# A change to a kernel

A Trainium2 kernel in Tile for eight cores. Each change is traced through the code before it is run; then its result is given, and at the end why.

## The inputs

From the reference program:

~~~python
kernel_name = 'mk_rec_standalone_d1_rec_r8_5ce131'
_drawn_inputs = setup_float32
def setup_float32(seed: int=0):
    np.random.seed(seed)
    _w = jnp.asarray
    def _rec_inputs():
        import jax
        import jax.numpy as jnp
        _rk = jax.random.key(0)
        r_inputs = -0.00171016 + 1.00035 * jax.random.normal(jax.random.fold_in(_rk, 1), (512, 40, 32), jnp.float32)
        return r_inputs
    r_inputs = _rec_inputs()
    def _L0_rec_setup():
        import jax, jax.numpy as jnp
        import numpy as np
        B, F0, K = (256, 40, 32)
        CIN_SIZE = [200, 200]
        def _cin(inputs, params):
            Bb, F0_, Kk = inputs.shape
            res = inputs
            outs = []
            for wq, wk, wv, cw in params:
                x0_wk = inputs * wk
                x0_wv = inputs * wv
                xi_wq = res * wq
                phi = jnp.einsum('bfk,bgk->bkfg', x0_wk, xi_wq)
                alpha = jax.nn.softmax(phi, axis=2)
                x = alpha * jnp.transpose(x0_wv, (0, 2, 1))[:, :, :, None]
                x = x.reshape(Bb, Kk, -1)
                out = jnp.einsum('bkc,cj->bjk', x, cw[0])
                outs.append(out)
                res = out
            cat = jnp.concatenate(outs, axis=1)
            return cat.sum(axis=-1)
        key = jax.random.key(0)
        ks = jax.random.split(key, 1 + 4 * len(CIN_SIZE))
        field_num = [F0] + CIN_SIZE
        d = {'inputs': jax.random.normal(ks[0], (B, F0, K), dtype=jnp.float32)}
        for i in range(len(CIN_SIZE)):
            d[f'wq{i}'] = jax.random.normal(ks[1 + 4 * i], (1, field_num[i], K), dtype=jnp.float32) * 0.05
            d[f'wk{i}'] = jax.random.normal(ks[2 + 4 * i], (1, F0, K), dtype=jnp.float32) * 0.05
            d[f'wv{i}'] = jax.random.normal(ks[3 + 4 * i], (1, F0, K), dtype=jnp.float32) * 0.05
            lim = (6.0 / (F0 * field_num[i] + field_num[i + 1])) ** 0.5
            d[f'cw{i}'] = jax.random.uniform(ks[4 + 4 * i], (1, F0 * field_num[i], field_num[i + 1]), minval=-lim, maxval=lim, dtype=jnp.float32)
        return d
    _L0_rec_all = _L0_rec_setup()
    _L0_rec_in = {k: v for k, v in _L0_rec_all.items() if k in ('wq0', 'wk0', 'wv0', 'cw0', 'wq1', 'wk1', 'wv1', 'cw1')}
    del _L0_rec_all
    return {'r_inputs': r_inputs, 'L0_rec_wq0': _L0_rec_in['wq0'], 'L0_rec_wk0': _L0_rec_in['wk0'], 'L0_rec_wv0': _L0_rec_in['wv0'], 'L0_rec_cw0': _L0_rec_in['cw0'], 'L0_rec_wq1': _L0_rec_in['wq1'], 'L0_rec_wk1': _L0_rec_in['wk1'], 'L0_rec_wv1': _L0_rec_in['wv1'], 'L0_rec_cw1': _L0_rec_in['cw1']}
def setup_float32(seed=0):
    import zlib
    import numpy as np
    out = dict(_drawn_inputs(seed))
    spreads = {}
    factors = {'L0_rec_wq0': 8.0, 'L0_rec_wk0': 8.0, 'L0_rec_wq1': 64.0, 'L0_rec_wk1': 64.0}
    for name, (base, spread) in spreads.items():
        noise = np.random.default_rng([zlib.crc32(name.encode()), seed]).standard_normal(out[name].shape)
        drawn = base * np.exp(spread * noise) if base else spread * noise
        out[name] = jnp.asarray(drawn.astype(out[name].dtype))
    for name, factor in factors.items():
        out[name] = (out[name] * factor).astype(out[name].dtype)
    return out
def setup_inputs():
    return {k: jnp.asarray(v).astype(jnp.bfloat16) for k, v in setup_float32(0).items()}
~~~

## The kernel

This version passes the check below.

~~~python
import numpy as np
import concourse.bass as bass
import concourse.tile as tile
from concourse import mybir
BF = mybir.dt.bfloat16
F32 = mybir.dt.float32
AF = mybir.ActivationFunctionType
OP = mybir.AluOpType
AX = mybir.AxisListType
def input_shard_spec():
    return {"r_inputs": (("core_a", "core_b", "hbm"), None, None)}
def _consts():
    p = np.arange(128)
    kk = np.arange(16)
    c32 = np.arange(32)
    c16 = np.arange(16)
    cols = {}
    cols["I"] = np.eye(128)
    cols["mkk"] = np.repeat((p[:, None] % 16 == kk[None, :]), 10, axis=1)
    cols["mk16"] = (p[:, None] % 16 == kk[None, :])
    cols["m8"] = (np.arange(40)[None, :] % 8 == p[:, None] // 16)
    cols["SA"] = (p[:, None] % 32 == p[None, :] % 32)
    cols["SB"] = (p[:, None] % 8 == p[None, :] % 8)
    cols["SC"] = (p[:, None] % 8 == p[None, :] % 8) & (p[:, None] < 96)
    for u in range(2):
        cols[f"dK{u}"] = (c32[None, :] == u * 16 + p[:, None] % 16)
    for b2 in range(2):
        cols[f"sb{b2}"] = (c16[None, :] == (p[:, None] % 8) * 2 + b2)
    cols["Z"] = np.zeros((128, 32))
    names, arrs, off = {}, [], 0
    for n, a in cols.items():
        names[n] = (off, a.shape[1])
        arrs.append(a.astype(np.float32))
        off += a.shape[1]
    tb = np.concatenate(arrs, axis=1)
    f = {}
    f["mfj"] = (p[:, None] // 32 == np.arange(4)[None, :])
    f["sgn"] = np.where((p[:, None] // 16) % 2 == 1, -1.0, 1.0)
    f["sC"] = (p[:, None] % 32 == c16[None, :])
    fn, fa, off = {}, [], 0
    for n, a in f.items():
        fn[n] = (off, a.shape[1])
        fa.append(a.astype(np.float32))
        off += a.shape[1]
    return names, tb, fn, np.concatenate(fa, axis=1)
def kernel(tc, ins, outs):
    nc = tc.nc
    import contextlib
    import ml_dtypes
    V, S, T, G = nc.vector, nc.scalar, nc.tensor, nc.gpsimd
    Q = nc.sync
    x = ins["r_inputs"]
    out = outs[0]
    cn, ctab, fn, ftab = _consts()
    ctab_d = nc.inline_tensor(ctab.astype(ml_dtypes.bfloat16), name="ctab")
    ftab_d = nc.inline_tensor(ftab, name="ftab")
    def v(t, off, *dims, p0=0, pn=None):
        base = t[:]
        ps, pc = base.ap[0]
        pn = pc - p0 if pn is None else pn
        return bass.AP(base.tensor, base.offset + p0 * ps + off, [[ps, pn]] + [list(q) for q in dims])
    def d(t, off, *dims):
        base = t[:]
        return bass.AP(base.tensor, base.offset + off, [list(q) for q in dims])
    with contextlib.ExitStack() as es:
        P = lambda name, bufs, **kw: es.enter_context(tc.tile_pool(name=name, bufs=bufs, **kw))
        cp = P("cp", 1)
        hp = P("hp", 2)
        qp = P("qp", 2)
        ep = P("ep", 1)
        dp = P("dp", 1, space=bass.MemoryType.DRAM)
        big = P("big", 3, space=bass.MemoryType.PSUM)
        pa = P("pa", 1, space=bass.MemoryType.PSUM)
        pb = P("pb", 1, space=bass.MemoryType.PSUM)
        par = {"n": 0, "both": True}
        def bank():
            par["n"] += 1
            if par["both"] and par["n"] % 2:
                return pa.tile([128, 512], F32, name="pa")
            return pb.tile([128, 512], F32, name="pb")
        S.preload_act_table_set("natural_log_exp_and_others")
        ct = cp.tile([128, ctab.shape[1]], BF, name="ct")
        ft = cp.tile([128, ftab.shape[1]], F32, name="ft")
        xn = cp.tile([80, 32, 32], BF, name="xn")
        wn = cp.tile([80, 5, 32], BF, name="wn")
        wqn = cp.tile([100, 2, 32], BF, name="wqn")
        def C(n, p0=0, pn=128):
            o, w = cn[n]
            return ct[p0:p0 + pn, o:o + w]
        def CB(n, *dims):
            a = C(n)
            return bass.AP(a.tensor, a.offset, [list(a.ap[0])] + [list(q) for q in dims])
        def F(n, j=0, w=1):
            o, _ = fn[n]
            return ft[:, o + j:o + j + w]
        Q.dma_start(out=xn[:, 0:8, :], in_=d(x, 0, [32, 80], [2560, 8], [1, 32]))
        S.dma_start(out=ct[:], in_=ctab_d[:])
        Q.dma_start(out=wn[0:40, 0, :], in_=ins["L0_rec_wk0"][0, :, :])
        S.dma_start(out=ft[:], in_=ftab_d[:])
        Q.dma_start(out=wn[0:40, 1, :], in_=ins["L0_rec_wq0"][0, :, :])
        S.dma_start(out=wn[0:40, 3, :], in_=ins["L0_rec_wk1"][0, :, :])
        for b2 in range(2):
            Q.dma_start(out=wn[b2 * 40:b2 * 40 + 40, 2, :], in_=ins["L0_rec_wv0"][0, :, :])
        S.dma_start(out=wn[0:40, 4, :], in_=ins["L0_rec_wv1"][0, :, :])
        Q.dma_start(out=xn[:, 8:32, :], in_=d(x, 16 * 1280, [32, 80], [2560, 24], [1, 32]))
        S.dma_start(out=wqn[:], in_=d(ins["L0_rec_wq1"], 0, [32, 100], [3200, 2], [1, 32]))
        cw0a = cp.tile([128, 10, 200], BF, name="cw0a")
        cw0b = cp.tile([128, 3, 200], BF, name="cw0b")
        cw1a = cp.tile([128, 50, 200], BF, name="cw1a")
        cw1b = cp.tile([80, 20, 200], BF, name="cw1b")
        vsel = [cp.tile([128, 8, 192], BF, name=f"vsel{i}") for i in range(2)]
        dB = cp.tile([128, 32 * 160], BF, name="dB")
        qba = cp.tile([128, 32, 4, 32], BF, name="qba")
        qbb = cp.tile([128, 32, 4, 8], BF, name="qbb")
        mine = cp.tile([128, 400], BF, name="mine")
        G.memset(cw0b[96:128, :, :], 0.0)
        C0 = (0, 3, 6, 7)
        cw0 = ins["L0_rec_cw0"]
        cw1 = ins["L0_rec_cw1"]
        for fj in range(4):
            G.dma_start(out=v(cw0a, 0, [200, 10], [1, 200], p0=32 * fj, pn=32),
                        in_=d(cw0, fj * 80000, [200, 32], [8000, 10], [1, 200]))
        Bd = dp.tile([8, 40, 200], BF, name="Bd")
        G.dma_start(out=d(Bd, 0, [200, 40], [8000, 8], [1, 200]), in_=d(cw0, 6400, [8000, 40], [200, 8], [1, 200]))
        for c in range(4):
            o, n = (0, 600) if c < 3 else (400, 200)
            G.dma_start(out=v(cw0b, o, [1, n], p0=32 * c, pn=32),
                        in_=d(Bd, C0[c] * 200 + o, [2000, 4], [8000, 8], [1, n]))
        for t in vsel:
            G.memset(t[:], 0.0)
        G.memset(mine[:], 0.0)
        Vd = dp.tile([4, 4, 40, 128], BF, name="Vd")
        Wd = dp.tile([4, 4, 4, 4, 384], BF, name="Wd")
        Qd = [dp.tile([8, 128, 200], BF, name=f"Qd{h}") for h in range(4)]
        Rd = [dp.tile([128, 200], BF, name=f"Rd{q}") for q in range(16)]
        Xd = [dp.tile([16, 64, 200], BF, name=f"Xd{h}") for h in range(4)]
        wt = {}
        def weights0():
            wd = hp.tile([40, 4, 2, 8, 16], BF, name="wd", tag="xd", bufs=1)
            V.tensor_copy(v(wd, 0, [128, 4], [16, 8], [1, 16]), v(wn, 0, [16, 4], [0, 8], [1, 16], pn=40))
            V.tensor_copy(v(wd, 512, [128, 4], [16, 8], [1, 16]), v(wn, 96, [16, 4], [0, 8], [1, 16], pn=40))
            wis = bank()
            for wi, w in enumerate((0, 2)):
                for i in range(4):
                    kh, b2 = divmod(i, 2)
                    T.matmul(wis[32 * i:32 * i + 32, wi * 40:wi * 40 + 40], lhsT=v(wd, (w * 2 + kh) * 128, [1, 32]),
                             rhs=C("I", 0, 40)[:, 0:40], start=True, stop=True, skip_group_check=True)
            wks = cp.tile([128, 2, 40], F32, name="wks")
            V.tensor_scalar(wks[:], v(wis, 0, [40, 2], [1, 40]), F("sgn"), None, OP.mult)
            wps = bank()
            for w in (1, 3):
                for kh in range(2):
                    T.matmul(wps[:, (w * 2 + kh) * 40:(w * 2 + kh) * 40 + 40], lhsT=v(wd, (w * 2 + kh) * 128, [1, 128]),
                             rhs=C("I", 0, 40)[:, 0:40], start=True, stop=True)
            wq0s = cp.tile([128, 2, 2, 40], BF, name="wq0s")
            V.tensor_scalar(wq0s[:], v(wps, 80, [40, 2], [0, 2], [1, 40]), F("sgn"), None, OP.mult)
            wv1m = cp.tile([128, 2, 2, 2, 40], BF, name="wv1m")
            for g in range(2):
                V.tensor_tensor(wv1m[:, g], v(wps, 240, [40, 2], [0, 2], [1, 40]), CB("m8", [0, 2], [0, 2], [1, 40]), OP.mult)
            wt.update(wks=wks, wq0s=wq0s, wv1m=wv1m)
        def weights1():
            wqd = hp.tile([100, 2, 2, 16, 8], BF, name="wqd", tag="xd", bufs=1)
            V.tensor_copy(v(wqd, 0, [128, 4], [8, 16], [1, 8]), v(wqn, 0, [16, 4], [1, 16], [0, 8]))
            wqp = bank()
            for gh in range(2):
                for kh in range(2):
                    T.matmul(wqp[:, kh * 200 + gh * 100:kh * 200 + gh * 100 + 100], lhsT=v(wqd, (gh * 2 + kh) * 128, [1, 128]),
                             rhs=C("I", 0, 100)[:, 0:100], start=True, stop=True)
            wq1r = cp.tile([128, 400], BF, name="wq1r")
            V.tensor_copy(wq1r[:], wqp[:, 0:400])
            wt["wq1r"] = wq1r
        st = {}
        def vload(h0, n):
            for h in range(h0, h0 + n):
                vn = hp.tile([80, 2, 16, 8], BF, name="vn")
                V.tensor_tensor(v(vn, 0, [128, 2], [1, 8], [8, 16]), v(xn, h * 256, [16, 2], [32, 8], [1, 16]),
                                v(wn, 64, [16, 2], [0, 8], [1, 16]), OP.mult)
                Q.dma_start(out=d(Vd, h * 20480, [128, 80], [10240, 2], [1, 128]), in_=vn[:])
            for c in range(4):
                Q.dma_start(out=d(Wd, c * 24576 + h0 * 1536, [384, n * 4], [6144, 4], [1, 384]),
                            in_=d(Vd, h0 * 20480 + C0[c] * 128, [5120, n * 4], [1280, 4], [1, 384]))
        def vread(h):
            vxa = hp.tile([128, 4, 10, 128], BF, name="vxa", bufs=1)
            for i in range(4):
                Q.dma_start(out=v(vxa, i * 1280, [1, 1280]), in_=d(Vd, h * 20480 + i * 5120, [1280, 4], [0, 32], [1, 1280]))
            vxb = hp.tile([128, 4, 384], BF, name="vxb", bufs=1)
            Q.dma_start(out=v(vxb, 0, [1, 1536]), in_=d(Wd, h * 1536, [6144, 16], [0, 8], [1, 1536]))
            st["vx", h] = vxa, vxb
        def prep(h):
            wks, wq0s = wt["wks"], wt["wq0s"]
            xd = hp.tile([80, 8, 2, 8, 16], BF, name="xd", tag="xd", bufs=1)
            V.tensor_copy(v(xd, 0, [128, 16], [16, 8], [1, 16]), v(xn, h * 256, [16, 16], [0, 8], [1, 16]))
            xi = bank()
            for g in range(8):
                for i in range(4):
                    kh, b2 = divmod(i, 2)
                    T.matmul(xi[32 * i:32 * i + 32, g * 40:g * 40 + 40], lhsT=v(xd, (g * 2 + kh) * 128, [1, 32]),
                             rhs=C("I", 0, 80)[:, b2 * 40:b2 * 40 + 40], start=True, stop=True, skip_group_check=True)
            xr = hp.tile([128, 32, 40], BF, name="xr", bufs=4)
            q0 = hp.tile([128, 32, 40], BF, name="q0", bufs=1)
            a0s = hp.tile([128, 8, 40], BF, name="a0s", bufs=1)
            a1d = hp.tile([128, 8, 40, 2], BF, name="a1d", bufs=4)
            for l in range(2):
                tmp = hp.tile([128, 8, 40], F32, name="atmp", bufs=1)
                V.tensor_tensor(tmp[:], v(xi, 0, [40, 8], [1, 40]), v(wks, l * 40, [0, 8], [1, 40]), OP.mult)
                mx = hp.tile([128, 8], F32, name="amx", bufs=2)
                V.tensor_reduce(mx[:], tmp[:], AX.X, OP.max)
                if l == 0:
                    V.tensor_tensor(a0s[:], tmp[:], v(mx, 0, [1, 8], [0, 40]), OP.subtract)
                else:
                    V.tensor_tensor(a1d[:], v(tmp, 0, [40, 8], [1, 40], [0, 2]), v(mx, 0, [1, 8], [0, 40], [0, 2]), OP.subtract)
            for u in range(2):
                L = big.tile([128, 2, 512], F32, name="big")
                for w in range(16):
                    g, i = divmod(u * 16 + w, 4)
                    kh, b2 = divmod(i, 2)
                    T.matmul(L[:, w // 8, w % 8 * 40:w % 8 * 40 + 40], lhsT=v(xd, (g * 2 + kh) * 128, [1, 128]),
                             rhs=C("I", 0, 80)[:, b2 * 40:b2 * 40 + 40], start=True, stop=True, skip_group_check=True)
                S.copy(v(xr, u * 640, [320, 2], [1, 320]), v(L, 0, [512, 2], [1, 320]))
                V.tensor_tensor(v(q0, u * 640, [160, 4], [1, 160]), v(xr, u * 640, [160, 4], [1, 160]),
                                v(wq0s, 0, [0, 4], [1, 160]), OP.mult)
            yield
            ab = bank()
            for i in range(4):
                for fj in range(4):
                    T.matmul(ab[32 * fj:32 * fj + 32, i * 80:i * 80 + 80], lhsT=C("I")[:, 32 * i:32 * i + 32],
                             rhs=v(a0s, fj * 10, [40, 8], [1, 10]), start=True, stop=True, skip_group_check=True)
            aB = hp.tile([128, 8, 4, 10], BF, name="aB", bufs=1)
            V.tensor_copy(v(aB, 0, [10, 4], [40, 8], [1, 10]), v(ab, 0, [80, 4], [10, 8], [1, 10]))
            st["xr", h], st["a1d", h] = xr, a1d
            st["e0", h] = (ep.tile([128, 4, 10, 128], BF, name="e0a", bufs=2), ep.tile([128, 4, 3, 128], BF, name="e0b", bufs=2))
            for hh in range(2):
                V.tensor_tensor(v(dB, hh * 2560, [160, 16], [10, 16], [1, 10]), v(aB, hh * 160, [10, 16], [0, 16], [1, 10]),
                                CB("mkk", [0, 16], [10, 16], [1, 10]), OP.mult)
                for fj in range(4):
                    V.tensor_scalar(v(qba, hh * 2048 + fj * 32, [128, 16], [1, 32]), v(q0, hh * 640, [40, 16], [1, 32]),
                                    F("mfj", fj), 0.0, OP.mult, OP.max)
                for fj in range(4):
                    V.tensor_scalar(v(qbb, hh * 512 + fj * 8, [32, 16], [1, 8]), v(q0, hh * 640 + 32, [40, 16], [1, 8]),
                                    F("mfj", fj), 0.0, OP.mult, OP.max)
            yield
        def l0unit(h, hh, u):
            e0a, e0b = st["e0", h]
            L = big.tile([128, 2, 512], F32, name="big")
            if u < 4:
                i = u
                for j in range(2):
                    for w in range(2):
                        blk = (hh * 4 + j * 2 + w) * 4 + i
                        T.matmul(v(L, j * 512 + w, [32, 10], [2, 16]), lhsT=v(qba, blk * 128, [1, 128]),
                                 rhs=v(dB, blk * 160, [1, 10], [10, 16]), start=True, stop=True, skip_group_check=True)
                S.activation(v(e0a, i * 1280 + hh * 4, [2, 2], [8, 160], [1, 2]), v(L, 0, [512, 2], [2, 160], [1, 2]), AF.Exp)
            else:
                for i in range(4):
                    for g in range(4):
                        blk = (hh * 4 + g) * 4 + i
                        for c in range(4):
                            T.matmul(v(L, i * 256 + g, [64, 3], [4, 16], p0=32 * c, pn=32), lhsT=v(qbb, blk * 32, [1, 32]),
                                     rhs=v(dB, blk * 160 + C0[c], [1, 3], [10, 16]), start=True, stop=True, skip_group_check=True)
                S.activation(v(e0b, hh * 4, [384, 4], [8, 48], [1, 4]), v(L, 0, [256, 4], [4, 48], [1, 4]), AF.Exp)
        def l0rest(h):
            e0a, e0b = st["e0", h]
            vxa, vxb = st["vx", h]
            wq1r = wt["wq1r"]
            r0 = hp.tile([128, 2, 512], BF, name="r0", bufs=1)
            for ty in range(2):
                sp = bank()
                nf = 10 if ty == 0 else 3
                for f in range(nf):
                    m = C("SA") if ty == 0 else C("SC" if f < 2 else "SB")
                    src = v(e0a, f * 128, [1280, 4], [1, 128]) if ty == 0 else v(e0b, f * 128, [384, 4], [1, 128])
                    T.matmul(sp[:], lhsT=m, rhs=src, start=(f == 0), stop=(f == nf - 1))
                    if f in (2, 5) and ty == 0:
                        yield
                yield
                S.activation(sp[:], sp[:], AF.Ln)
                S.activation(r0[:, ty, :], sp[:], AF.Exp, scale=-1.0)
            def norm(i):
                V.tensor_tensor(e0a[:, i], e0a[:, i], v(r0, i * 128, [0, 10], [1, 128]), OP.mult)
                V.tensor_tensor(e0a[:, i], e0a[:, i], vxa[:, i], OP.mult)
            for i in range(4):
                norm(i)
                if i == 0:
                    V.tensor_tensor(e0b[:], e0b[:], v(r0, 512, [128, 4], [0, 3], [1, 128]), OP.mult)
                    V.tensor_tensor(e0b[:], e0b[:], v(vxb, 0, [384, 4], [1, 384]), OP.mult)
            yield
            o0 = hp.tile([128, 4, 200], BF, name="o0", bufs=1)
            qs = hp.tile([128, 4, 2, 200], BF, name="qs", bufs=1)
            for i2 in range(2):
                O = bank()
                for w in range(2):
                    i = i2 * 2 + w
                    for n in range(13):
                        l, r = (e0a[:, i, n, :], cw0a[:, n, :]) if n < 10 else (e0b[:, i, n - 10, :], cw0b[:, n - 10, :])
                        T.matmul(O[:, w * 200:w * 200 + 200], lhsT=l, rhs=r, start=(n == 0), stop=(n == 12), skip_group_check=True)
                        if n == 6:
                            yield
                    yield
                V.tensor_copy(o0[:, 2 * i2:2 * i2 + 2, :], v(O, 0, [200, 2], [1, 200]))
                qq = hp.tile([128, 2, 200], BF, name="qq", bufs=1)
                V.tensor_tensor(qq[:], o0[:, 2 * i2:2 * i2 + 2, :], v(wq1r, i2 * 200, [0, 2], [1, 200]), OP.mult)
                V.tensor_scalar(v(qs, i2 * 800, [400, 2], [1, 200]), qq[:], 0.0, None, OP.max)
                V.tensor_scalar(v(qs, i2 * 800 + 200, [400, 2], [1, 200]), qq[:], -1.0, 0.0, OP.mult, OP.max)
            Q.dma_start(out=d(Qd[h], 0, [200, 128], [25600, 8], [1, 200]), in_=v(qs, 0, [200, 8], [1, 200]))
            q1 = hp.tile([128, 8, 200], BF, name="q1")
            Q.dma_start(out=v(q1, 0, [1, 1600]), in_=d(Qd[h], 0, [1600, 128], [1, 1600]))
            st["q1", h] = q1
            yield
            pp = bank()
            for i in range(4):
                T.matmul(pp[32 * h:32 * h + 16, 0:200], lhsT=C(f"sb{i % 2}"), rhs=o0[:, i, :], start=(i == 0), stop=(i == 3))
            V.tensor_copy(mine[32 * h:32 * h + 16, 0:200], pp[32 * h:32 * h + 16, 0:200])
        def l1pre(q):
            h, ql = divmod(q, 4)
            a1d, xr = st["a1d", h], st["xr", h]
            d1 = qp.tile([128, 2, 40, 16], BF, name="d1")
            V.tensor_tensor(v(d1, 0, [16, 80], [2, 8], [1, 2]), v(a1d, ql * 160, [2, 80], [0, 8], [1, 2]),
                            CB("mk16", [0, 80], [2, 8], [1, 2]), OP.mult)
            st["d1", q] = d1
            st["e1", q] = ep.tile([128, 2, 4, 5, 200], BF, name="e1", bufs=3)
        def l1pair(q, n):
            h, ql = divmod(q, 4)
            q1, d1, e1 = st["q1", h], st["d1", q], st["e1", q]
            def lmm(o, g, i, f5):
                T.matmul(o, lhsT=v(d1, g * 640 + f5 * 128, [1, 128], p0=32 * i, pn=32),
                         rhs=v(q1, (ql * 2 + g) * 200, [1, 200], p0=32 * i, pn=32), start=True, stop=True, skip_group_check=True)
            Ls = [big.tile([128, 2, 512], F32, name="big") for _ in range(2)]
            for f in range(2):
                for i in range(4):
                    g, f5 = (n // 2, n % 2 * 2 + f) if n < 4 else (f, 4)
                    lmm(Ls[i // 2][:, i % 2, f * 200:f * 200 + 200], g, i, f5)
            for j in range(2):
                if n < 4:
                    S.activation(v(e1, n // 2 * 4000 + j * 2000 + n % 2 * 400, [1000, 2], [1, 400]),
                                 v(Ls[j], 0, [512, 2], [1, 400]), AF.Exp)
                else:
                    S.activation(v(e1, j * 2000 + 800, [1000, 2], [4000, 2], [1, 200]),
                                 v(Ls[j], 0, [512, 2], [200, 2], [1, 200]), AF.Exp)
        def l1S(q):
            e1 = st["e1", q]
            sp = pa.tile([128, 512], F32, name="pa")
            for f5 in range(5):
                for b2 in range(2):
                    for t in range(4):
                        T.matmul(sp[32 * t:32 * t + 32, 0:200], lhsT=C(f"dK{b2}"),
                                 rhs=v(e1, (t * 2 + b2) * 1000 + f5 * 200, [1, 200]),
                                 start=(f5 == 0 and b2 == 0), stop=(f5 == 4 and b2 == 1), skip_group_check=True)
            st["sp", q] = sp
        def l1r(q):
            sp = st["sp", q]
            S.activation(sp[:, 0:200], sp[:, 0:200], AF.Ln)
            r1 = qp.tile([128, 200], BF, name="r1")
            S.activation(r1[:], sp[:, 0:200], AF.Exp, scale=-1.0)
            Q.dma_start(out=d(Rd[q], 0, [200, 8], [1600, 16], [1, 200]), in_=r1[:])
            rr = qp.tile([128, 8, 200], BF, name="rr")
            Q.dma_start(out=v(rr, 0, [1, 1600]), in_=d(Rd[q], 0, [0, 8], [1600, 16], [1, 1600]))
            st["rr", q] = rr
        def l1norm(q):
            h, ql = divmod(q, 4)
            e1, rr, vs = st["e1", q], st["rr", q], vsel[q % 2]
            V.tensor_tensor(v(vs, 0, [192, 8], [40, 5], [1, 8]), v(st["xr", h], ql * 320, [40, 8], [8, 5], [1, 8]),
                            v(wt["wv1m"], 0, [40, 8], [8, 5], [1, 8]), OP.mult)
            for t in range(4):
                V.tensor_tensor(v(e1, t * 2000, [1000, 2], [200, 5], [1, 200]), v(e1, t * 2000, [1000, 2], [200, 5], [1, 200]),
                                v(rr, t * 400, [200, 2], [0, 5], [1, 200]), OP.mult)
        def l1k(q):
            h, ql = divmod(q, 4)
            e1, vs = st["e1", q], vsel[q % 2]
            kp = pa.tile([128, 512], F32, name="pa")
            for f5 in range(4):
                for kh in range(2):
                    for b in range(4):
                        blk = b // 2 * 4 + kh * 2 + b % 2
                        T.matmul(kp[32 * b:32 * b + 32, 0:200], lhsT=v(vs, blk * 192 + f5 * 32, [1, 32]),
                                 rhs=v(e1, blk * 1000 + f5 * 200, [1, 200]),
                                 start=(f5 == 0 and kh == 0), stop=(f5 == 3 and kh == 1), skip_group_check=True)
            for kh in range(2):
                for b in range(4):
                    blk = b // 2 * 4 + kh * 2 + b % 2
                    T.matmul(kp[32 * b:32 * b + 32, 200:400], lhsT=v(vs, blk * 192 + 160, [1, 32]),
                             rhs=v(e1, blk * 1000 + 800, [1, 200]),
                             start=(kh == 0), stop=(kh == 1), skip_group_check=True)
            xs = qp.tile([128, 2, 200], BF, name="xs")
            V.tensor_copy(xs[:], kp[:, 0:400].rearrange("p (a b) -> p a b", a=2))
            for a in range(2):
                Q.dma_start(out=d(Xd[h], ql * 4 * 12800 + a * 6400, [12800, 4], [1, 6400]), in_=xs[:, a, :])
        def fin(h):
            xa = hp.tile([128, 16, 50], BF, name="xa", bufs=1)
            xb = hp.tile([80, 16, 20], BF, name="xb", bufs=1)
            Q.dma_start(out=v(xa, 0, [50, 16], [1, 50]), in_=d(Xd[h], 0, [50, 128], [12800, 16], [1, 50]))
            Q.dma_start(out=v(xb, 0, [20, 16], [1, 20]), in_=d(Xd[h], 6400, [20, 80], [12800, 16], [1, 20]))
            yield
            fp = bank()
            for i in range(4):
                T.matmul(fp[32 * i:32 * i + 32, 0:200], lhsT=C("Z"), rhs=cw1a[:, 0, :], start=True, stop=False, skip_group_check=True)
            seq = [[("a", c) for c in range(50) if c % 4 == i] + [("b", c) for c in range(20) if c % 4 == i] for i in range(4)]
            for n in range(max(len(s) for s in seq)):
                for i in range(4):
                    if n >= len(seq[i]):
                        continue
                    ty, c = seq[i][n]
                    if ty == "a":
                        lhsT, rhs = v(xa, c, [50, 16]), cw1a[:, c, :]
                    else:
                        lhsT, rhs = v(xb, c, [20, 16]), cw1b[:, c, :]
                    T.matmul(fp[32 * i:32 * i + 16, 0:200], lhsT=lhsT, rhs=rhs, start=False, stop=(n == len(seq[i]) - 1),
                             skip_group_check=True)
                if n % 6 == 5:
                    yield
            yield
            fs = hp.tile([128, 200], F32, name="fs", bufs=1)
            V.tensor_copy(fs[:], fp[:, 0:200])
            f2 = bank()
            T.matmul(f2[32 * h:32 * h + 16, 0:200], lhsT=F("sC", 0, 16), rhs=fs[:], start=True, stop=True)
            V.tensor_copy(mine[32 * h:32 * h + 16, 200:400], f2[32 * h:32 * h + 16, 0:200])
        B = []
        def bstep():
            while B:
                try:
                    next(B[0])
                    return
                except StopIteration:
                    B.pop(0)
        def run(g):
            for _ in g:
                pass
        def units(h):
            return [(h, hh, u) for hh in range(2) for u in range(5)]
        weights0()
        run(prep(0))
        for u in units(0):
            l0unit(*u)
        vload(0, 1)
        vread(0)
        weights1()
        run(l0rest(0))
        run(prep(1))
        for u in units(1):
            l0unit(*u)
        vload(1, 3)
        vread(1)
        G.dma_start(out=v(cw1a, 0, [1, 10000]), in_=d(cw1, 0, [10000, 128], [1, 10000]))
        G.dma_start(out=v(cw1b, 0, [1, 4000]), in_=d(cw1, 32 * 40000, [4000, 80], [1, 4000]))
        r1g = l0rest(1)
        for _ in range(5):
            next(r1g)
        run(prep(2))
        for u in units(2):
            l0unit(*u)
        def late(h):
            vread(h)
            yield from l0rest(h)
        B.extend([r1g, prep(3), late(2), late(3), fin(0), fin(1)])
        with tc.manual_schedule(engines={mybir.EngineType.PE, mybir.EngineType.Activation}):
            par["both"] = False
            us = []
            for q in range(16):
                l1pre(q)
                for s in range(5):
                    l1pair(q, s)
                    if s == 0 and q > 0:
                        l1S(q - 1)
                        if q > 1:
                            l1norm(q - 2)
                    elif s == 3 and q > 1:
                        l1k(q - 2)
                    else:
                        bstep()
                    if s == 1 and q > 0:
                        l1r(q - 1)
                    if us:
                        for _ in range(2):
                            l0unit(*us.pop(0))
                        bstep()
                    if q == 4 and s == 0:
                        us = units(3)
            par["both"] = True
            l1S(15)
            l1norm(14)
            l1r(15)
            l1k(14)
            l1norm(15)
            while B:
                bstep()
            run(fin(2))
            l1k(15)
            run(fin(3))
        every = hp.tile([128, 8, 400], BF, name="every", tag="vxa", bufs=1)
        with tc.collective(replica_groups=[list(range(8))], shared_outs=[every[:]], sems=1) as cc:
            (recv,) = cc.sems
            cc.remote_dma_broadcast_einops(every[:], mine[:], remote_sem=recv, repeat="R p f -> S p R f")
            cc.wait_inc(recv, 16, acquire=[every[:]])
        for h in range(4):
            nc.sync.dma_start(out=d(out, h * 16 * 400, [400, 16], [64 * 400, 8], [1, 400]),
                              in_=v(every, 0, [400, 8], [1, 400], p0=32 * h, pn=16))
~~~

## The check

Each version is built for the chip and then run in the instruction-level simulator with its race detector on. The run must end, and the outputs must be finite and agree with the reference within bounds. A version can fail by a data race, a semaphore race, a deadlock, NaN or inf, wrong values, a read of memory that it has not written, or a refusal by the build. The simulator fills memory that was never written with NaN and refuses most reads of bytes that still belong to an earlier tile. Tile gives a tile its slot at its first write; tiles of one tag take their slots in the order in which the code first writes them, while other ready work may be reordered; a deadlock over slots is found when the kernel is built. The race detector takes semaphore waits and drains, with what follows from them, as order. Queue order serves between TensorE's matmuls and transposes, except in the row-tile case below; on another engine it does not order a compute instruction's write after an earlier compute instruction's read, whatever the distance. It also counts as data races, when nothing orders them, two engines on one PSUM bank and 32-partition quadrant, reads included; two matmuls from different row tiles of one tiling mode into one bank and quadrant; and two Pool instructions in which different Q7 cores both read or both write the same 16 partitions, the cores being counted from each operand's start partition. A wait on an engine's compute instruction covers its earlier compute instructions. Most reads of SBUF or PSUM bytes last written under another tensor's name are refused, padding included.

## Change 1, to the kernel above

~~~diff
--- before.py
+++ after.py
@@ -72,12 +72,13 @@
         big = P("big", 3, space=bass.MemoryType.PSUM)
         pa = P("pa", 1, space=bass.MemoryType.PSUM)
         pb = P("pb", 1, space=bass.MemoryType.PSUM)
-        par = {"n": 0, "both": True}
-        def bank():
-            par["n"] += 1
-            if par["both"] and par["n"] % 2:
-                return pa.tile([128, 512], F32, name="pa")
+        def bankA():
+            return pa.tile([128, 512], F32, name="pa")
+        def bankB():
             return pb.tile([128, 512], F32, name="pb")
+        def bankL():
+            t = big.tile([128, 2, 512], F32, name="big")
+            return t[:, 0, :]
         S.preload_act_table_set("natural_log_exp_and_others")
         ct = cp.tile([128, ctab.shape[1]], BF, name="ct")
         ft = cp.tile([128, ftab.shape[1]], F32, name="ft")
@@ -96,27 +97,30 @@
         Q.dma_start(out=xn[:, 0:8, :], in_=d(x, 0, [32, 80], [2560, 8], [1, 32]))
         S.dma_start(out=ct[:], in_=ctab_d[:])
         Q.dma_start(out=wn[0:40, 0, :], in_=ins["L0_rec_wk0"][0, :, :])
-        S.dma_start(out=ft[:], in_=ftab_d[:])
-        Q.dma_start(out=wn[0:40, 1, :], in_=ins["L0_rec_wq0"][0, :, :])
+        S.dma_start(out=wn[0:40, 1, :], in_=ins["L0_rec_wq0"][0, :, :])
+        Q.dma_start(out=ft[:], in_=ftab_d[:])
         S.dma_start(out=wn[0:40, 3, :], in_=ins["L0_rec_wk1"][0, :, :])
-        for b2 in range(2):
-            Q.dma_start(out=wn[b2 * 40:b2 * 40 + 40, 2, :], in_=ins["L0_rec_wv0"][0, :, :])
+        Q.dma_start(out=wn[0:40, 2, :], in_=ins["L0_rec_wv0"][0, :, :])
         S.dma_start(out=wn[0:40, 4, :], in_=ins["L0_rec_wv1"][0, :, :])
+        Q.dma_start(out=wn[40:80, 2, :], in_=ins["L0_rec_wv0"][0, :, :])
+        S.dma_start(out=wqn[:], in_=d(ins["L0_rec_wq1"], 0, [32, 100], [3200, 2], [1, 32]))
         Q.dma_start(out=xn[:, 8:32, :], in_=d(x, 16 * 1280, [32, 80], [2560, 24], [1, 32]))
-        S.dma_start(out=wqn[:], in_=d(ins["L0_rec_wq1"], 0, [32, 100], [3200, 2], [1, 32]))
         cw0a = cp.tile([128, 10, 200], BF, name="cw0a")
         cw0b = cp.tile([128, 3, 200], BF, name="cw0b")
         cw1a = cp.tile([128, 50, 200], BF, name="cw1a")
         cw1b = cp.tile([80, 20, 200], BF, name="cw1b")
         vsel = [cp.tile([128, 8, 192], BF, name=f"vsel{i}") for i in range(2)]
         dB = cp.tile([128, 32 * 160], BF, name="dB")
-        qba = cp.tile([128, 32, 4, 32], BF, name="qba")
+        qn = cp.tile([128, 32, 40], BF, name="qn")
         qbb = cp.tile([128, 32, 4, 8], BF, name="qbb")
         mine = cp.tile([128, 400], BF, name="mine")
-        G.memset(cw0b[96:128, :, :], 0.0)
         C0 = (0, 3, 6, 7)
         cw0 = ins["L0_rec_cw0"]
         cw1 = ins["L0_rec_cw1"]
+        G.memset(cw0b[96:128, :, :], 0.0)
+        for t in vsel:
+            G.memset(t[:], 0.0)
+        G.memset(mine[:], 0.0)
         for fj in range(4):
             G.dma_start(out=v(cw0a, 0, [200, 10], [1, 200], p0=32 * fj, pn=32),
                         in_=d(cw0, fj * 80000, [200, 32], [8000, 10], [1, 200]))
@@ -126,9 +130,6 @@
             o, n = (0, 600) if c < 3 else (400, 200)
             G.dma_start(out=v(cw0b, o, [1, n], p0=32 * c, pn=32),
                         in_=d(Bd, C0[c] * 200 + o, [2000, 4], [8000, 8], [1, n]))
-        for t in vsel:
-            G.memset(t[:], 0.0)
-        G.memset(mine[:], 0.0)
         Vd = dp.tile([4, 4, 40, 128], BF, name="Vd")
         Wd = dp.tile([4, 4, 4, 4, 384], BF, name="Wd")
         Qd = [dp.tile([8, 128, 200], BF, name=f"Qd{h}") for h in range(4)]
@@ -139,7 +140,7 @@
             wd = hp.tile([40, 4, 2, 8, 16], BF, name="wd", tag="xd", bufs=1)
             V.tensor_copy(v(wd, 0, [128, 4], [16, 8], [1, 16]), v(wn, 0, [16, 4], [0, 8], [1, 16], pn=40))
             V.tensor_copy(v(wd, 512, [128, 4], [16, 8], [1, 16]), v(wn, 96, [16, 4], [0, 8], [1, 16], pn=40))
-            wis = bank()
+            wis = bankA()
             for wi, w in enumerate((0, 2)):
                 for i in range(4):
                     kh, b2 = divmod(i, 2)
@@ -147,7 +148,7 @@
                              rhs=C("I", 0, 40)[:, 0:40], start=True, stop=True, skip_group_check=True)
             wks = cp.tile([128, 2, 40], F32, name="wks")
             V.tensor_scalar(wks[:], v(wis, 0, [40, 2], [1, 40]), F("sgn"), None, OP.mult)
-            wps = bank()
+            wps = bankB()
             for w in (1, 3):
                 for kh in range(2):
                     T.matmul(wps[:, (w * 2 + kh) * 40:(w * 2 + kh) * 40 + 40], lhsT=v(wd, (w * 2 + kh) * 128, [1, 128]),
@@ -161,7 +162,7 @@
         def weights1():
             wqd = hp.tile([100, 2, 2, 16, 8], BF, name="wqd", tag="xd", bufs=1)
             V.tensor_copy(v(wqd, 0, [128, 4], [8, 16], [1, 8]), v(wqn, 0, [16, 4], [1, 16], [0, 8]))
-            wqp = bank()
+            wqp = bankA()
             for gh in range(2):
                 for kh in range(2):
                     T.matmul(wqp[:, kh * 200 + gh * 100:kh * 200 + gh * 100 + 100], lhsT=v(wqd, (gh * 2 + kh) * 128, [1, 128]),
@@ -186,11 +187,11 @@
             vxb = hp.tile([128, 4, 384], BF, name="vxb", bufs=1)
             Q.dma_start(out=v(vxb, 0, [1, 1536]), in_=d(Wd, h * 1536, [6144, 16], [0, 8], [1, 1536]))
             st["vx", h] = vxa, vxb
-        def prep(h):
+        def prep(h, first=False):
             wks, wq0s = wt["wks"], wt["wq0s"]
             xd = hp.tile([80, 8, 2, 8, 16], BF, name="xd", tag="xd", bufs=1)
             V.tensor_copy(v(xd, 0, [128, 16], [16, 8], [1, 16]), v(xn, h * 256, [16, 16], [0, 8], [1, 16]))
-            xi = bank()
+            xi = bankA()
             for g in range(8):
                 for i in range(4):
                     kh, b2 = divmod(i, 2)
@@ -200,7 +201,7 @@
             q0 = hp.tile([128, 32, 40], BF, name="q0", bufs=1)
             a0s = hp.tile([128, 8, 40], BF, name="a0s", bufs=1)
             a1d = hp.tile([128, 8, 40, 2], BF, name="a1d", bufs=4)
-            for l in range(2):
+            def amake(l):
                 tmp = hp.tile([128, 8, 40], F32, name="atmp", bufs=1)
                 V.tensor_tensor(tmp[:], v(xi, 0, [40, 8], [1, 40]), v(wks, l * 40, [0, 8], [1, 40]), OP.mult)
                 mx = hp.tile([128, 8], F32, name="amx", bufs=2)
@@ -209,6 +210,9 @@
                     V.tensor_tensor(a0s[:], tmp[:], v(mx, 0, [1, 8], [0, 40]), OP.subtract)
                 else:
                     V.tensor_tensor(a1d[:], v(tmp, 0, [40, 8], [1, 40], [0, 2]), v(mx, 0, [1, 8], [0, 40], [0, 2]), OP.subtract)
+            amake(0)
+            if not first:
+                amake(1)
             for u in range(2):
                 L = big.tile([128, 2, 512], F32, name="big")
                 for w in range(16):
@@ -220,7 +224,7 @@
                 V.tensor_tensor(v(q0, u * 640, [160, 4], [1, 160]), v(xr, u * 640, [160, 4], [1, 160]),
                                 v(wq0s, 0, [0, 4], [1, 160]), OP.mult)
             yield
-            ab = bank()
+            ab = bankB()
             for i in range(4):
                 for fj in range(4):
                     T.matmul(ab[32 * fj:32 * fj + 32, i * 80:i * 80 + 80], lhsT=C("I")[:, 32 * i:32 * i + 32],
@@ -232,12 +236,12 @@
             for hh in range(2):
                 V.tensor_tensor(v(dB, hh * 2560, [160, 16], [10, 16], [1, 10]), v(aB, hh * 160, [10, 16], [0, 16], [1, 10]),
                                 CB("mkk", [0, 16], [10, 16], [1, 10]), OP.mult)
-                for fj in range(4):
-                    V.tensor_scalar(v(qba, hh * 2048 + fj * 32, [128, 16], [1, 32]), v(q0, hh * 640, [40, 16], [1, 32]),
-                                    F("mfj", fj), 0.0, OP.mult, OP.max)
+                V.tensor_scalar(v(qn, hh * 640, [1, 640]), v(q0, hh * 640, [1, 640]), 0.0, None, OP.max)
                 for fj in range(4):
                     V.tensor_scalar(v(qbb, hh * 512 + fj * 8, [32, 16], [1, 8]), v(q0, hh * 640 + 32, [40, 16], [1, 8]),
                                     F("mfj", fj), 0.0, OP.mult, OP.max)
+            if first:
+                amake(1)
             yield
         def l0unit(h, hh, u):
             e0a, e0b = st["e0", h]
@@ -247,8 +251,11 @@
                 for j in range(2):
                     for w in range(2):
                         blk = (hh * 4 + j * 2 + w) * 4 + i
-                        T.matmul(v(L, j * 512 + w, [32, 10], [2, 16]), lhsT=v(qba, blk * 128, [1, 128]),
-                                 rhs=v(dB, blk * 160, [1, 10], [10, 16]), start=True, stop=True, skip_group_check=True)
+                        for fj in range(4):
+                            T.matmul(v(L, j * 512 + w, [32, 10], [2, 16], p0=32 * fj, pn=32),
+                                     lhsT=v(qn, blk * 40, [1, 32], p0=32 * fj, pn=32),
+                                     rhs=v(dB, blk * 160, [1, 10], [10, 16], p0=32 * fj, pn=32),
+                                     start=True, stop=True, skip_group_check=True)
                 S.activation(v(e0a, i * 1280 + hh * 4, [2, 2], [8, 160], [1, 2]), v(L, 0, [512, 2], [2, 160], [1, 2]), AF.Exp)
             else:
                 for i in range(4):
@@ -258,55 +265,69 @@
                             T.matmul(v(L, i * 256 + g, [64, 3], [4, 16], p0=32 * c, pn=32), lhsT=v(qbb, blk * 32, [1, 32]),
                                      rhs=v(dB, blk * 160 + C0[c], [1, 3], [10, 16]), start=True, stop=True, skip_group_check=True)
                 S.activation(v(e0b, hh * 4, [384, 4], [8, 48], [1, 4]), v(L, 0, [256, 4], [4, 48], [1, 4]), AF.Exp)
-        def l0rest(h):
+        def l0rest(h, first=False):
             e0a, e0b = st["e0", h]
             vxa, vxb = st["vx", h]
             wq1r = wt["wq1r"]
+            bk = bankL if first else bankB
             r0 = hp.tile([128, 2, 512], BF, name="r0", bufs=1)
             for ty in range(2):
-                sp = bank()
+                sp = bk() if ty else bankB()
                 nf = 10 if ty == 0 else 3
                 for f in range(nf):
                     m = C("SA") if ty == 0 else C("SC" if f < 2 else "SB")
                     src = v(e0a, f * 128, [1280, 4], [1, 128]) if ty == 0 else v(e0b, f * 128, [384, 4], [1, 128])
-                    T.matmul(sp[:], lhsT=m, rhs=src, start=(f == 0), stop=(f == nf - 1))
+                    T.matmul(v(sp, 0, [1, 512]), lhsT=m, rhs=src, start=(f == 0), stop=(f == nf - 1), skip_group_check=True)
                     if f in (2, 5) and ty == 0:
                         yield
                 yield
-                S.activation(sp[:], sp[:], AF.Ln)
-                S.activation(r0[:, ty, :], sp[:], AF.Exp, scale=-1.0)
+                S.activation(v(sp, 0, [1, 512]), v(sp, 0, [1, 512]), AF.Ln)
+                S.activation(r0[:, ty, :], v(sp, 0, [1, 512]), AF.Exp, scale=-1.0)
             def norm(i):
                 V.tensor_tensor(e0a[:, i], e0a[:, i], v(r0, i * 128, [0, 10], [1, 128]), OP.mult)
                 V.tensor_tensor(e0a[:, i], e0a[:, i], vxa[:, i], OP.mult)
-            for i in range(4):
-                norm(i)
-                if i == 0:
-                    V.tensor_tensor(e0b[:], e0b[:], v(r0, 512, [128, 4], [0, 3], [1, 128]), OP.mult)
-                    V.tensor_tensor(e0b[:], e0b[:], v(vxb, 0, [384, 4], [1, 384]), OP.mult)
-            yield
             o0 = hp.tile([128, 4, 200], BF, name="o0", bufs=1)
             qs = hp.tile([128, 4, 2, 200], BF, name="qs", bufs=1)
-            for i2 in range(2):
-                O = bank()
-                for w in range(2):
-                    i = i2 * 2 + w
-                    for n in range(13):
-                        l, r = (e0a[:, i, n, :], cw0a[:, n, :]) if n < 10 else (e0b[:, i, n - 10, :], cw0b[:, n - 10, :])
-                        T.matmul(O[:, w * 200:w * 200 + 200], lhsT=l, rhs=r, start=(n == 0), stop=(n == 12), skip_group_check=True)
-                        if n == 6:
-                            yield
-                    yield
-                V.tensor_copy(o0[:, 2 * i2:2 * i2 + 2, :], v(O, 0, [200, 2], [1, 200]))
-                qq = hp.tile([128, 2, 200], BF, name="qq", bufs=1)
-                V.tensor_tensor(qq[:], o0[:, 2 * i2:2 * i2 + 2, :], v(wq1r, i2 * 200, [0, 2], [1, 200]), OP.mult)
-                V.tensor_scalar(v(qs, i2 * 800, [400, 2], [1, 200]), qq[:], 0.0, None, OP.max)
-                V.tensor_scalar(v(qs, i2 * 800 + 200, [400, 2], [1, 200]), qq[:], -1.0, 0.0, OP.mult, OP.max)
-            Q.dma_start(out=d(Qd[h], 0, [200, 128], [25600, 8], [1, 200]), in_=v(qs, 0, [200, 8], [1, 200]))
-            q1 = hp.tile([128, 8, 200], BF, name="q1")
-            Q.dma_start(out=v(q1, 0, [1, 1600]), in_=d(Qd[h], 0, [1600, 128], [1, 1600]))
-            st["q1", h] = q1
-            yield
-            pp = bank()
+            Os = {}
+            def contract(i, n0, n1):
+                i2, w = divmod(i, 2)
+                if n0 == 0 and w == 0:
+                    Os[i2] = bk() if i2 else bankB()
+                O = Os[i2]
+                for n in range(n0, n1):
+                    l, r = (e0a[:, i, n, :], cw0a[:, n, :]) if n < 10 else (e0b[:, i, n - 10, :], cw0b[:, n - 10, :])
+                    T.matmul(v(O, w * 200, [1, 200]), lhsT=l, rhs=r, start=(n == 0), stop=(n == 12), skip_group_check=True)
+                if n1 == 13 and w == 1:
+                    V.tensor_copy(o0[:, 2 * i2:2 * i2 + 2, :], v(O, 0, [200, 2], [1, 200]))
+                    qq = hp.tile([128, 2, 200], BF, name="qq", bufs=1)
+                    V.tensor_tensor(qq[:], o0[:, 2 * i2:2 * i2 + 2, :], v(wq1r, i2 * 200, [0, 2], [1, 200]), OP.mult)
+                    V.tensor_scalar(v(qs, i2 * 800, [400, 2], [1, 200]), qq[:], 0.0, None, OP.max)
+                    V.tensor_scalar(v(qs, i2 * 800 + 200, [400, 2], [1, 200]), qq[:], -1.0, 0.0, OP.mult, OP.max)
+                    Q.dma_start(out=d(Qd[h], i2 * 102400, [200, 128], [25600, 4], [1, 200]), in_=v(qs, i2 * 800, [200, 4], [1, 200]))
+                    Q.dma_start(out=v(st["q1", h], 0, [1, 1600], p0=64 * i2, pn=64), in_=d(Qd[h], i2 * 102400, [1600, 64], [1, 1600]))
+            st["q1", h] = hp.tile([128, 8, 200], BF, name="q1")
+            norm(0)
+            V.tensor_tensor(e0b[:], e0b[:], v(r0, 512, [128, 4], [0, 3], [1, 128]), OP.mult)
+            yield
+            V.tensor_tensor(e0b[:], e0b[:], v(vxb, 0, [384, 4], [1, 384]), OP.mult)
+            norm(1)
+            yield
+            norm(2)
+            contract(0, 0, 7)
+            yield
+            contract(0, 7, 13)
+            yield
+            norm(3)
+            contract(1, 0, 7)
+            yield
+            contract(1, 7, 13)
+            yield
+            for i in (2, 3):
+                contract(i, 0, 7)
+                yield
+                contract(i, 7, 13)
+                yield
+            pp = bankB()
             for i in range(4):
                 T.matmul(pp[32 * h:32 * h + 16, 0:200], lhsT=C(f"sb{i % 2}"), rhs=o0[:, i, :], start=(i == 0), stop=(i == 3))
             V.tensor_copy(mine[32 * h:32 * h + 16, 0:200], pp[32 * h:32 * h + 16, 0:200])
@@ -390,7 +411,7 @@
             Q.dma_start(out=v(xa, 0, [50, 16], [1, 50]), in_=d(Xd[h], 0, [50, 128], [12800, 16], [1, 50]))
             Q.dma_start(out=v(xb, 0, [20, 16], [1, 20]), in_=d(Xd[h], 6400, [20, 80], [12800, 16], [1, 20]))
             yield
-            fp = bank()
+            fp = bankB()
             for i in range(4):
                 T.matmul(fp[32 * i:32 * i + 32, 0:200], lhsT=C("Z"), rhs=cw1a[:, 0, :], start=True, stop=False, skip_group_check=True)
             seq = [[("a", c) for c in range(50) if c % 4 == i] + [("b", c) for c in range(20) if c % 4 == i] for i in range(4)]
@@ -410,7 +431,7 @@
             yield
             fs = hp.tile([128, 200], F32, name="fs", bufs=1)
             V.tensor_copy(fs[:], fp[:, 0:200])
-            f2 = bank()
+            f2 = bankB()
             T.matmul(f2[32 * h:32 * h + 16, 0:200], lhsT=F("sC", 0, 16), rhs=fs[:], start=True, stop=True)
             V.tensor_copy(mine[32 * h:32 * h + 16, 200:400], f2[32 * h:32 * h + 16, 0:200])
         B = []
@@ -427,35 +448,37 @@
         def units(h):
             return [(h, hh, u) for hh in range(2) for u in range(5)]
         weights0()
-        run(prep(0))
+        vload(0, 1)
+        vread(0)
+        run(prep(0, True))
         for u in units(0):
             l0unit(*u)
-        vload(0, 1)
-        vread(0)
         weights1()
-        run(l0rest(0))
+        run(l0rest(0, True))
         run(prep(1))
         for u in units(1):
             l0unit(*u)
         vload(1, 3)
         vread(1)
-        G.dma_start(out=v(cw1a, 0, [1, 10000]), in_=d(cw1, 0, [10000, 128], [1, 10000]))
-        G.dma_start(out=v(cw1b, 0, [1, 4000]), in_=d(cw1, 32 * 40000, [4000, 80], [1, 4000]))
         r1g = l0rest(1)
-        for _ in range(5):
+        for _ in range(6):
             next(r1g)
-        run(prep(2))
-        for u in units(2):
-            l0unit(*u)
         def late(h):
             vread(h)
             yield from l0rest(h)
-        B.extend([r1g, prep(3), late(2), late(3), fin(0), fin(1)])
+        def loadw():
+            for n in range(5):
+                G.dma_start(out=v(cw1a, n * 2000, [1, 2000]), in_=d(cw1, n * 2000, [10000, 128], [1, 2000]))
+                yield
+            G.dma_start(out=v(cw1b, 0, [1, 4000]), in_=d(cw1, 32 * 40000, [4000, 80], [1, 4000]))
+        B.extend([prep(2), r1g, prep(3), late(2), late(3), fin(0), fin(1)])
+        lw = loadw()
         with tc.manual_schedule(engines={mybir.EngineType.PE, mybir.EngineType.Activation}):
-            par["both"] = False
             us = []
             for q in range(16):
                 l1pre(q)
+                if 3 <= q < 9:
+                    next(lw, None)
                 for s in range(5):
                     l1pair(q, s)
                     if s == 0 and q > 0:
@@ -472,9 +495,8 @@
                         for _ in range(2):
                             l0unit(*us.pop(0))
                         bstep()
-                    if q == 4 and s == 0:
-                        us = units(3)
-            par["both"] = True
+                    if (q, s) in ((1, 0), (3, 2)):
+                        us = units(2 + q // 2)
             l1S(15)
             l1norm(14)
             l1r(15)
~~~

### Trace

1. Hunks in order.
- `bank()` with its `par` switch becomes `bankA` (pool `pa`, 1 slot), `bankB` (pool `pb`, 1 slot) and `bankL` (half of a `big` tile).
- Load DMAs for `ft`, `wn`, `wqn` and `xn` change queue or place.
- `qba` is replaced by `qn` [128,32,40]; the `vsel` and `mine` memsets move up.
- `weights0` and `weights1` take fixed banks.
- `prep` gains `first`, puts the `a` work in `amake(l)`, and writes one `qn` instead of four masked `qba` copies.
- `l0unit` splits each u<4 matmul into four K=32 row tiles.
- `l0rest` is rewritten: `contract`, new yields, and Qd/q1 moved in two halves.
- `fin` takes `bankB`.
- The main program moves `vload(0,1)` and `vread(0)` earlier, takes six steps of `r1g`, moves `prep(2)` to the head of `B`, issues `units(2)` from inside the q loop at (1,0) and `units(3)` at (3,2), and spreads the `cw1` loads.

2. Banks outside the loop. In `weights0`, `wis` is on pa and `wps` on pb, each read by V before its slot is reused. In `prep(0, True)`, `xi` keeps pa until `amake(1)` at the end; between them only `ab` (pb) and `big` tiles are taken. `weights1` asks for pa after that. In `l0rest(0, True)` the sequence is pb, big, pb, big, pb; `v(sp, 0, [1, 512])` stays within the 512 columns of `t[:, 0, :]`. This closes: each tile has all its accesses emitted before its slot's next user.

3. Loads and memsets. `wn[40:80, 2, :]` and `wn[0:40, 2, :]` are still both written before `vload` reads `v(wn, 64, ...)` on 80 partitions. `ft` is written before `F("sgn")`. `G.memset(cw0b[96:128])` still precedes its DMA. Closed.

4. Is `qn` with row tiles equal to the masked `qba`? Before, output rows 32*fj..+31 summed only over partitions of group fj, since `F("mfj", fj)` zeroed the others, and `OP.max` with 0 clipped. Now `qn` is max(q0, 0), and `lhsT=v(qn, blk * 40, [1, 32], p0=32 * fj, pn=32)` with `dB` on the same partitions gives the same sum. For hh=1, blk starts at 16 and 16*40 = 640 matches `hh * 640`. The values agree.

5. Do the row tiles collide in PSUM? Row tile fj writes only partitions 32*fj..32*fj+31, so one quadrant receives one row tile. The Trainium skill's PSUM page puts the hazard between row tiles at one bank × quadrant and measures different quadrants as clean. The earlier user of a `big` slot is drained by its `S.activation` before release. Closed.

6. Are the q1 halves right? `Qd[h]` holds 8*25600 = 204800 elements. Half i2 is written at `i2 * 102400` as four blocks of 25600, and read as 64 partitions of 1600, which is 102400. The halves meet exactly, and the read follows the write of its own half.

7. Yields per generator. `prep` yields twice (after the u loop, and at the end). `l0rest`: f=2 (1), f=5 (2), end of ty 0 (3), end of ty 1 (4), after norm(0) (5), after norm(1) (6), contract(0,0,7) (7), contract(0,7,13) (8), contract(1,0,7) (9), contract(1,7,13) (10), i=2 (11, 12), i=3 (13, 14), then `pp` and the end. `for _ in range(6): next(r1g)` leaves `r1g` at yield 6, so eight yielding steps remain.

8. The q loop by hand, with `B = [prep(2), r1g, prep(3), late(2), ...]`. At q=0 the `else` branch runs `bstep` for all five s.
- b1: prep(2) part 1. b2: prep(2) part 2, which sets `st["e0", 2]`. b3: prep(2) ends and r1g reaches yield 7. b4: yield 8. b5: yield 9.

At q=1:
- s=0 runs `l1S(0)` and no bstep; then `us = units(2)`.
- s=1: b6 reaches yield 10; units (0,0), (0,1) as (hh,u); b7 yield 11.
- s=2: b8 yield 12; units (0,2), (0,3); b9 yield 13.
- s=3: `q > 1` is false, so b10 reaches yield 14; units (0,4), (1,0); b11 ends r1g with `pp`, pops it, and runs prep(3) part 1.
- s=4: b12 runs prep(3) part 2; then units (1,1), (1,2); b13.
- q=2, s=0: units (1,3), (1,4).

`units(2)` was set late enough for prep(2). The question is whether prep(3) and late(2) come too early.

9. b12 against the remaining units of h=2. Part 2 of prep(3) writes `dB`, `qn` and `qbb`, which are single `cp` tiles shared by all h. Units (2,1,1) to (2,1,4) are emitted after it and read `qn` and `dB`, the last one `qbb` and `dB`. Tile keeps the order of the code as written between these writes and reads, so these four units compute logits of h=3 and store exp of them into `e0` of h=2. This is wrong data, finite at that point.

10. b13 goes further. `next(prep(3))` raises StopIteration, it is popped, and the `while B` in `bstep` proceeds at once to `late(2)`: `vread(2)`, then `l0rest(2)` up to its first yield. That issues the matmuls for f = 0, 1, 2 with `src = v(e0a, f * 128, [1280, 4], [1, 128])`, all four i and all 128 columns.

11. Who has written those bytes? `S.activation(v(e0a, i * 1280 + hh * 4, [2, 2], [8, 160], [1, 2]), ...)` fills, for one i, only columns whose index mod 8 lies in hh*4..hh*4+3. By b13 the hh=0 units, and (1,0), (1,1), (1,2), have been emitted. Unit (1,3), which fills columns 4..7 mod 8 of i=3, comes only at q=2, s=0. The matmul therefore reads 64 of the 128 columns of i=3 per f before any write under this tile's name.

12. What lies in those bytes? `e0a` has `bufs=2`; h=0 and h=1 are its first two tiles, so h=2 takes the slot of h=0 once `l0rest(0)` is through. The unwritten columns still belong to the `e0a` of h=0, a read that the check refuses. A wait on the later write is impossible, as the reader precedes it in the code; PE and Activation are also under `manual_schedule`.

13. Could slots deadlock before that? `l1S(0)`'s `sp` (pa) is last read in `l1r(0)` at q=1, s=1, ahead of prep(3)'s `xi` on pa at b11. pb goes r1g's `O` tiles, `pp`, prep(3)'s `ab`, then late(2)'s `sp`, each finished before the next. `vxa` for h=2 follows r1g's norm(3). `big` tiles are each drained by S in the same call. The first write of `e0a` for h=2 needs only tiles of h=0 that are finished. No cycle is seen.

14. The rest. `units(3)` starts at q=3, s=3, after prep(3), and `e0` of h=1 is free by then. The last piece of `cw1b` is emitted at q=8, before `fin(0)` reaches it only if `B` has not got there; this does not change the verdict.

15. Ranking. The read at b13 is certain on every schedule, because it follows from the order of the code. It is met in mid-run, before the wrong values of step 9 could be compared at the end. The forecast is a refused read of `e0a` bytes that still hold the tile of h=0, with wrong values as the outcome if such a read were let through.

Verdict before the run: it reads memory that it has not written, or goes out of bounds (chance of passing: 3 in 100).

### Result

The version read memory that it had not written, or went out of bounds.

~~~text
concourse.bass_interp.WorkerFailure: Worker process crashed during simulation: 1 (exit code 1), 2 (exit code 1), 3 (exit code 1), 4 (exit code 1), 5 (exit code 1), 6 (exit code 1), 7 (exit code 1), 8 (exit code 1)
Worker 1 raised RuntimeError: Attempt to read data for sbuf tensor e0a_1314 (id: 81) accessed memory that's potentially conflicting with
- e0a_323 (line 235, id: 36)
(The other workers' errors are in this exception's `raised`, and on stderr.)
~~~

## Trying a fix

Steps 10 to 12 found this fault: `e0a_1314` is the tile of h=2, read by `late(2)` at b13, and `e0a_323` is the h=0 tile whose slot it reuses. Starting `units(2)` at (0,1) also mends step 9's overwrite of `qn`, `dB` and `qbb`.

~~~diff
--- before.py
+++ after.py
@@ -496,5 +496,5 @@
                             l0unit(*us.pop(0))
                         bstep()
-                    if (q, s) in ((1, 0), (3, 2)):
+                    if (q, s) in ((0, 1), (3, 2)):
                         us = units(2 + q // 2)
             l1S(15)
~~~

b2 finishes the writes of prep(2) at (0,1). The ten units follow in pairs at (0,2), (0,3), (0,4), (1,0) and (1,1), before b11 starts prep(3); b12 and b13 follow them. `xi` then takes pa after `l1r(0)`. For h=3, the units end at (4,2) just before b27 starts `late(3)`. Slot order is the new risk, though b14 and later steps keep nearly their old places; wrong values hidden earlier remain possible. Chance of passing: 86 in 100.

The patched version passed the check.

By the printed loops `units(2)`, set at (0, 1), are all emitted before `prep(3)` part 2 and before `late(2)`, and the pass bears this out. This cures both the early read and step 9's overwrite, with no added wait; the patched version was not run on a chip. It keeps the rest of the change and moves only the start of `units(2)` from (1, 0) to (0, 1). The order still rests on step counts: units of h=3 end at (4, 2), just before that step's `bstep()` enters `late(3)`.

## Why change 1 failed

The deciding rule comes from the check's text: most reads of a tile's bytes are refused while they still belong to an earlier tile of its slot. Tile orders dependent accesses as the code emits them, so a reader emitted first does not wait for a later write. Before the change, `prep(2)` and all ten of its units ran ahead of the loop, so `late(2)` could not overtake them.

A chip would sum stale h=0 data and give wrong values (not run).

The trace in hindsight. The forecast was right. One citation is too wide: in step 5 the clean quadrants that the page measures are those of two different engines, and for row tiles the page also quotes a vendor rule by whole bank. The check's own rule, by bank and quadrant, is what carries that step. Steps 5 and 13 are also wrong on how `big` tiles are drained: `prep` uses `S.copy`, and the `bankL` tile of `contract` is copied out by V in a later call of `contract`, before the next `big` tile is asked for. This does not change the verdict.

Steps 8 to 12 decided it: the count of `bstep()` calls to b13, the 64 unwritten columns of i=3, and the slot of h=0.

Step 9's second fault is also real in the code: four units run after `prep(3)` rewrites `dB`, `qn` and `qbb`. The patched version lacks it, since its last two units of h=2 come at (1, 1) and the rewrite at (1, 2); no run showed its wrong values.

Step 14 left `cw1b` against `fin(0)` open. By the printed loops the last load is at q=8 and the first matmul of `fin(0)` at q=9, so the order holds; the patched version keeps it and passed. That the build finished and the simulator reached this read settles step 13's deadlock doubt at build time.

To carry over. When work is moved into a list of generators paced by step counts, emit the calls by hand and check that every writer of a tile is emitted before the generator that reads it, and that every reader of a shared input is emitted before the generator that overwrites it.
